# A change to a kernel

A Trainium2 kernel in Tile for eight cores. Each change is traced through the code before it is run; then its result is given, and at the end why.

## The inputs

From the reference program:

~~~python
kernel_name = 'mk_macaron_d1_jaxref_r8_a9ba8a'
_drawn_inputs = setup_float32
def setup_float32(seed: int=0):
    np.random.seed(seed)
    _w = jnp.asarray
    def _L0_attn_setup():
        import jax, jax.numpy as jnp
        import numpy as np
        NUM_HEADS = 16
        key = jax.random.key(0)
        x = jax.random.normal(key, (4, 256, 128), dtype=jnp.float32)
        return {'x': x}
    _L0_attn_in = _L0_attn_setup()
    def _L0_ffn_setup():
        import jax, jax.numpy as jnp
        import numpy as np
        D_MODEL = 128
        NUM_EXPERTS = 8
        TOP_K = 2
        B, S = (4, 256)
        key = jax.random.key(0)
        ks = jax.random.split(key, 7)
        scale_in = 1.0 / np.sqrt(D_MODEL)
        scale_hid = 1.0 / np.sqrt(2 * D_MODEL)
        return {'x': jax.random.normal(ks[0], (B, S, D_MODEL), dtype=jnp.float32), 'Wg': jax.random.normal(ks[1], (D_MODEL, NUM_EXPERTS), dtype=jnp.float32) * scale_in, 'bg': jnp.zeros((NUM_EXPERTS,), dtype=jnp.float32), 'W1': jax.random.normal(ks[2], (NUM_EXPERTS, D_MODEL, 2 * D_MODEL), dtype=jnp.float32) * scale_in, 'b1': jnp.zeros((NUM_EXPERTS, 2 * D_MODEL), dtype=jnp.float32), 'W2': jax.random.normal(ks[3], (NUM_EXPERTS, 2 * D_MODEL, D_MODEL), dtype=jnp.float32) * scale_hid, 'b2': jnp.zeros((NUM_EXPERTS, D_MODEL), dtype=jnp.float32)}
    _L0_ffn_in = _L0_ffn_setup()
    _d = {'L0_attn_x': _L0_attn_in['x'], 'L0_ffn_Wg': _L0_ffn_in['Wg'], 'L0_ffn_bg': _L0_ffn_in['bg'], 'L0_ffn_W1': _L0_ffn_in['W1'], 'L0_ffn_b1': _L0_ffn_in['b1'], 'L0_ffn_W2': _L0_ffn_in['W2'], 'L0_ffn_b2': _L0_ffn_in['b2']}
    _x0 = _d['L0_attn_x']
    _d['L0_attn_x'] = jax.random.normal(jax.random.fold_in(jax.random.key(0), 1), (16, 512, 128), dtype=_x0.dtype)
    del _x0
    return _d
def setup_float32(seed=0):
    import zlib
    import numpy as np
    out = dict(_drawn_inputs(seed))
    spreads = {'L0_ffn_bg': (0.0, 0.1), 'L0_ffn_b1': (0.0, 0.1), 'L0_ffn_b2': (0.0, 0.1)}
    factors = {}
    for name, (base, spread) in spreads.items():
        noise = np.random.default_rng([zlib.crc32(name.encode()), seed]).standard_normal(out[name].shape)
        drawn = base * np.exp(spread * noise) if base else spread * noise
        out[name] = jnp.asarray(drawn.astype(out[name].dtype))
    for name, factor in factors.items():
        out[name] = (out[name] * factor).astype(out[name].dtype)
    return out
def setup_inputs():
    return {k: jnp.asarray(v).astype(jnp.bfloat16) for k, v in setup_float32(0).items()}
~~~

## The kernel

This version passes the check below.

~~~python
import numpy as np
import ml_dtypes
import concourse.bass as bass
from concourse import mybir
BF = mybir.dt.bfloat16
F32 = mybir.dt.float32
AF = mybir.ActivationFunctionType
OP = mybir.AluOpType
AX = mybir.AxisListType
P = 128
NE = 8
NH = 16
SHIFT = 40.0
GUARD = 72.0
WARM = 30
def input_shard_spec():
    return {"L0_attn_x": (("core_a", "core_b", "hbm"), None, None)}
def _constants():
    ident = np.eye(P, dtype=np.float32)
    center = np.eye(P, dtype=np.float32)
    center[P - 1, :] = -1.0
    center[:, P - 1] = 0.0
    mean = np.full((P, P), -1.0 / 512.0, dtype=np.float32)
    last = np.zeros((P, P), dtype=np.float32)
    last[0, P - 1] = 1.0
    d = np.arange(P) % 32
    cols = np.zeros((P, 2), dtype=np.float32)
    cols[:, 0] = np.where(d < 8, GUARD / 0.5, 0.0)
    cols[:, 1] = d == 9
    return np.concatenate([ident, center, mean, last, cols], axis=1).astype(ml_dtypes.bfloat16)
def kernel(tc, ins, outs):
    nc = tc.nc
    x_in, out = ins["L0_attn_x"], outs[0]
    cst_dram = nc.inline_tensor(_constants(), name="cst")
    NCST = P * 4 + 2
    import contextlib
    with contextlib.ExitStack() as es:
        es.enter_context(tc.block(schedule_with_timeline_sim=True))
        cp = es.enter_context(tc.sbuf_pool(name="const", bufs=1))
        wk = es.enter_context(tc.sbuf_pool(name="work", bufs=2))
        sm = es.enter_context(tc.sbuf_pool(name="small", bufs=4))
        ep = es.enter_context(tc.sbuf_pool(name="e", bufs=1))
        ps_z = es.enter_context(tc.psum_pool(name="ps_z", bufs=2))
        ps_f = es.enter_context(tc.psum_pool(name="ps_f", bufs=1))
        ps_m = es.enter_context(tc.psum_pool(name="ps_m", bufs=1))
        dp = es.enter_context(tc.tile_pool(name="dram", bufs=2, space=bass.MemoryType.DRAM))
        sc_es = contextlib.ExitStack()
        ps_sc = sc_es.enter_context(tc.psum_pool(name="ps_sc", bufs=2))
        x0 = cp.tile([P, 4, P], BF, name="x0")
        nc.sync.dma_start(out=x0[:], in_=x_in[0, :, :].rearrange("(p k) d -> p k d", k=4))
        wgr = cp.tile([P, NE], BF, name="wgr")
        nc.sync.dma_start(out=wgr[:], in_=ins["L0_ffn_Wg"][:, :])
        x1in = cp.tile([P, 4, P], BF, name="x1in")
        nc.sync.dma_start(out=x1in[:], in_=x_in[1, :, :].rearrange("(p k) d -> p k d", k=4))
        bgr = cp.tile([1, NE], BF, name="bgr")
        nc.sync.dma_start(out=bgr[:], in_=ins["L0_ffn_bg"][:].rearrange("(o e) -> o e", o=1))
        cst = cp.tile([P, NCST], BF, name="cst")
        nc.scalar.dma_start(out=cst[:], in_=cst_dram[:, :])
        b1r = cp.tile([1, NE * 256], BF, name="b1r")
        nc.scalar.dma_start(out=b1r[:], in_=ins["L0_ffn_b1"][:, :].rearrange("(o e) h -> o (e h)", o=1))
        w1 = cp.tile([P, NE, 256], BF, name="w1")
        for q in range(2):
            nc.scalar.dma_start(out=w1[:, 4 * q : 4 * q + 4, :], in_=ins["L0_ffn_W1"][4 * q : 4 * q + 4, :, :].rearrange("e d h -> d e h"))
        b2 = cp.tile([P, P], BF, name="b2")
        nc.vector.memset(b2[:], 0.0)
        nc.sync.dma_start(out=b2[0:NE, :], in_=ins["L0_ffn_b2"][:, :])
        w2 = cp.tile([P, NE, 2, P], BF, name="w2")
        nc.sync.dma_start(out=w2[:], in_=ins["L0_ffn_W2"][:, :, :].rearrange("e (p c) d -> p e (c d)", c=2))
        xs_in = [x0, x1in]
        eps = cp.tile([P, 1], F32, name="eps")
        nc.vector.memset(eps[:], 1e-5)
        nshift = cp.tile([P, 1], F32, name="nshift")
        nc.vector.memset(nshift[:], -SHIFT)
        mhalf = cp.tile([P, 4, 1], F32, name="mhalf")
        nc.gpsimd.memset(mhalf[:], -0.5)
        ident = cst[:, 0:P]
        center = cst[:, P : 2 * P]
        ones = cst[:, 2 * P : 3 * P]
        lastrow = cst[0:1, 3 * P : 4 * P]
        gcols = cp.tile([P, 2], F32, name="gcols")
        nc.gpsimd.tensor_copy(gcols[:], cst[:, 4 * P : 4 * P + 2])
        hot = cp.tile([P, 1], BF, name="hot")
        nc.gpsimd.memset(hot[:], 1.0)
        ident32 = cp.tile([P, P], F32, name="ident32")
        nc.scalar.copy(ident32[:], ident)
        nc.scalar.preload_act_table_set("natural_log_exp_and_others")
        xa_s, cx_s = [], []
        for i in range(3):
            v = cp.tile([P, 4, P], F32, name=f"xa{i}")
            nc.gpsimd.memset(v[:, :, P - 1 : P], 1.0)
            xa_s.append(v)
            v = cp.tile([P, 4, P], BF, name=f"cx{i}")
            nc.gpsimd.memset(v[:], 0.0)
            cx_s.append(v)
        turn = [0]
        warm = cp.tile([P, 256], BF, name="warm")
        nc.vector.memset(warm[:], 0.0)
        def warm_up(n):
            w = ps_z.tile([P, 256], F32, tag="z", name="w")
            for _ in range(n):
                nc.tensor.matmul(w[:], lhsT=warm[:, 0:P], rhs=warm[:, 0:256], start=True, stop=True)
        def fill(n):
            w = ps_z.tile([P, 512], F32, tag="z", name="w")
            for _ in range(n):
                nc.tensor.matmul(w[:], lhsT=warm[:, 0:P], rhs=cst[:, 0:512], start=True, stop=True)
        wg = cp.tile([P, 2, NE], BF, name="wg")
        def prep_wg():
            t = ps_f.tile([P, NE], F32, tag="f", name="t")
            nc.tensor.matmul(t[:], lhsT=center, rhs=wgr[:], start=True, stop=False)
            nc.tensor.matmul(t[:], lhsT=lastrow, rhs=bgr[:], start=False, stop=True)
            nc.vector.tensor_copy(wg[:, 0, :], t[:])
            nc.vector.tensor_tensor(wg[:, 1, :], t[:], wg[:, 0, :], OP.subtract)
        w1c = cp.tile([P, NE, 2, P], BF, name="w1c")
        def prep_w1():
            for q in range(2):
                t = ps_sc.tile([P, 2, 512], F32, tag="sc", name="t")
                for i in range(2):
                    qq = 2 * q + i
                    nc.tensor.matmul(t[:, i, :], lhsT=center, rhs=w1[:, 2 * qq : 2 * qq + 2, :], start=True, stop=False)
                    nc.tensor.matmul(t[:, i, :], lhsT=lastrow, rhs=b1r[:, qq * 512 : qq * 512 + 512], start=False, stop=True)
                for i in range(2):
                    src = t[:, i, :].rearrange("q (e p c) -> q e c p", c=2, e=2)
                    dst = w1c[:, 4 * q + 2 * i : 4 * q + 2 * i + 2, :, :]
                    nc.scalar.copy(dst, src)
        xm = []
        va = cp.tile([P, 8, 4, 4, 32], BF, name="va")
        xhT = cp.tile([P, 8, 512], BF, name="xhT")
        mus = cp.tile([P, 8], F32, name="mus")
        over = cp.tile([P, 2], BF, name="over")
        def prep_attn_tiles():
            for g in range(4):
                nc.gpsimd.memset(va[:, 2 * g : 2 * g + 2], 0.0)
                nc.gpsimd.memset(va[:, 2 * g : 2 * g + 2, :, :, 8:9], 1.0)
            v = cp.tile([P, 4, 4, 512], BF, name="xm")
            for g in range(4):
                nc.gpsimd.memset(v[:, g], 0.0)
            xm.append(v)
        x1 = [cp.tile([P, 4, P], F32, name=f"x1_{b}") for b in range(2)]
        x2 = [cp.tile([P, 4, P], F32, name=f"x2_{b}") for b in range(2)]
        xo = [cp.tile([P, 4, P], BF, name=f"xo_{b}") for b in range(2)]
        def ln_stats(src, nk, pool_pow=False):
            st = sm.tile([P, nk, 6], F32, tag="st", name="st")
            mv = sm.tile([P, nk, 2], F32, tag="mv", name="mv")
            for k in range(nk):
                nc.vector.bn_stats(st[:, k, :], src[:, k, :])
            for k in range(nk):
                nc.vector.bn_aggr(mv[:, k, :], st[:, k, :])
            rs = sm.tile([P, nk, 1], F32, tag="rs", name="rs")
            if pool_pow:
                nc.gpsimd.tensor_scalar(out=rs[:], in0=mv[:, :, 1:2], scalar1=1e-5, scalar2=None, op0=OP.add)
                nc.gpsimd.tensor_tensor(rs[:], rs[:], mhalf[:, 0:nk, :], OP.pow)
            else:
                nc.scalar.activation(rs[:], mv[:, :, 1:2], AF.Ln, bias=eps[:])
                nc.scalar.activation(rs[:], rs[:], AF.Exp, scale=-0.5)
            return mv, rs
        def ffn_prep(src, tagp, busy=False, bcast=0):
            pool, tag = tagp
            nk = src.shape[1]
            N = nk * P
            mv, rs = ln_stats(src, nk, busy)
            i = turn[0] % 3
            turn[0] += 1
            xa, cx = xa_s[i], cx_s[i]
            for k in range(nk):
                nc.vector.tensor_scalar(out=xa[:, k, 0 : P - 1], in0=src[:, k, 0 : P - 1], scalar1=mv[:, k, 0:1], scalar2=rs[:, k, :], op0=OP.subtract, op1=OP.mult)
            pt = pool.tile([P, N], F32, tag=tag, name="pt")
            for k in range(nk):
                nc.tensor.transpose(pt[:, k * P : k * P + P], xa[:, k, :], ident32[:])
            xT = wk.tile([P, N], BF, tag="xT", name="xT", bufs=4)
            if busy:
                nc.vector.tensor_copy(xT[:], pt[:])
            else:
                nc.scalar.copy(xT[:], pt[:])
            xl = wk.tile([P, N], BF, tag="xl", name="xl")
            nc.vector.tensor_tensor(xl[:], pt[:], xT[:], OP.subtract)
            p = [xT]
            yield p
            lg = pool.tile([P, nk, NE], F32, tag=tag, name="lg")
            for k in range(nk):
                ks = slice(k * P, k * P + P)
                nc.tensor.matmul(lg[:, k, :], lhsT=xT[:, ks], rhs=wg[:, 0, :], start=True, stop=False)
                nc.tensor.matmul(lg[:, k, :], lhsT=xT[:, ks], rhs=wg[:, 1, :], start=False, stop=False)
                nc.tensor.matmul(lg[:, k, :], lhsT=xl[:, ks], rhs=wg[:, 0, :], start=False, stop=True)
            m8 = sm.tile([P, nk, 8], F32, tag="m8", name="m8")
            for k in range(nk):
                nc.vector.max(m8[:, k, :], lg[:, k, :])
            d = sm.tile([P, nk, NE], F32, tag="d", name="d")
            nc.vector.tensor_tensor(d[:], lg[:], m8[:, :, 0:1].to_broadcast([P, nk, NE]), OP.subtract)
            mk = sm.tile([P, nk, NE], F32, tag="mk", name="mk")
            nc.vector.tensor_tensor(mk[:], lg[:], m8[:, :, 1:2].to_broadcast([P, nk, NE]), OP.is_ge)
            ex = sm.tile([P, nk, NE], F32, tag="ex", name="ex")
            nc.scalar.activation(ex[:], d[:], AF.Exp)
            ew = sm.tile([P, nk, NE], F32, tag="ew", name="ew")
            nc.vector.tensor_tensor(ew[:], ex[:], mk[:], OP.mult)
            s = sm.tile([P, nk, 1], F32, tag="s", name="s")
            nc.vector.reduce_sum(s[:], ew[:], axis=AX.X)
            r = sm.tile([P, nk, 1], F32, tag="r", name="r")
            nc.vector.reciprocal(r[:], s[:])
            c32 = wk.tile([P, nk, NE], F32, tag="c32", name="c32", bufs=4)
            nc.vector.scalar_tensor_tensor(out=c32[:], in0=ew[:], scalar=0.5, in1=r[:].to_broadcast([P, nk, NE]), op0=OP.mult, op1=OP.mult)
            nc.vector.tensor_copy(cx[:, 0:nk, 0:NE], c32[:])
            p.extend([cx, c32])
            yield p
            ct = pool.tile([P, N], BF, tag=tag, name="ct")
            for k in range(nk):
                nc.tensor.transpose(ct[:, k * P : k * P + P], cx[:, k, :], ident)
            combT = wk.tile([P, N], BF, tag="combT", name="combT", bufs=4)
            nc.vector.tensor_copy(combT[:], ct[:])
            cb_all = None
            if bcast:
                cd = dp.tile([bcast, N], BF, tag="cd", name="cd")
                nc.gpsimd.dma_start(out=cd[:], in_=combT[NE - bcast : NE, :])
                cb_all = wk.tile([P, bcast, N], BF, tag="cball", name="cball", bufs=1)
                nc.gpsimd.dma_start(out=cb_all[:], in_=cd[:].rearrange("(o e) n -> o (e n)", o=1).to_broadcast([P, bcast * N]))
            p.extend([combT, cb_all])
            yield p
        class Ffn:
            def __init__(self, src, dst, prep, ytag, how, split=False):
                self.src, self.dst, self.prep, self.ytag, self.how = src, dst, prep, ytag, how
                self.nk = src.shape[1]
                self.split = split
                self.N = self.nk * P
                self.y = self.acc = None
                self.base = src
                self.h = {}
                self.xe = {}
            def second(self, out_t, h, e, first, last):
                for k in range(self.nk):
                    for c in range(2):
                        nc.tensor.matmul(out_t[:, k, :], lhsT=h[:, c, k * P : k * P + P], rhs=w2[:, e, c, :], start=(first and c == 0), stop=(last and c == 1), skip_group_check=True)
            def z(self, e, zt, wide, eng, cs=(0, 1)):
                N, nk, how = self.N, self.nk, self.how[e]
                if 0 in cs:
                    self.cb(e)
                    self.h[e] = wk.tile([P, 2, N], BF, tag="h", name="h", bufs=4)
                xe, h = self.xe[e], self.h[e]
                w = 2 if wide else 1
                for c0 in range(0, 2, w):
                    if c0 not in cs:
                        continue
                    z = zt[0].tile([P, w, N], F32, tag=zt[1], name="z", bufs=2)
                    for c in range(w):
                        nc.tensor.matmul(z[:, c, :], lhsT=w1c[:, e, c0 + c, :], rhs=xe[:], start=True, stop=True)
                    hs = h[:, c0 : c0 + w, :]
                    if how == "s":
                        cbs = self.prep[4][:, e - NE + self.prep[4].shape[1], :]
                        nc.vector.scalar_tensor_tensor(out=hs, in0=z[:], scalar=0.0, in1=cbs.unsqueeze(1).to_broadcast([P, w, N]), op0=OP.max, op1=OP.mult)
                    elif eng == "v":
                        nc.vector.tensor_scalar(out=hs, in0=z[:], scalar1=0.0, scalar2=None, op0=OP.max)
                    else:
                        nc.scalar.activation(hs, z[:], AF.Relu)
            def cb(self, e):
                if e in self.xe:
                    return
                N, nk, how = self.N, self.nk, self.how[e]
                xe = self.prep[0]
                if how == "p":
                    cx = self.prep[1]
                    cb = ps_z.tile([P, N], BF, tag="z", name="cb")
                    for k in range(nk):
                        nc.tensor.transpose(cb[:, k * P : k * P + P], cx[:, k, e : e + 1].to_broadcast([P, P]), ident)
                    xt = xe
                    xe = wk.tile([P, N], BF, tag="xse", name="xse", bufs=5)
                    nc.vector.tensor_tensor(xe[:], xt[:], cb[:], OP.mult)
                self.xe[e] = xe
            def s(self, e, yt=None):
                yt = yt or (ps_z, "z")
                nk, how, h = self.nk, self.how[e], self.h.pop(e)
                if how == "a":
                    first = self.acc is None
                    if first:
                        self.acc = wk.tile([P, nk, P], F32, tag="acc", name="acc")
                    ye = yt[0].tile([P, nk, P], F32, tag=yt[1], name="ye")
                    self.second(ye, h, e, True, True)
                    into, self.base = self.acc[:], self.base if first else self.acc[:]
                    for k in range(nk):
                        nc.vector.scalar_tensor_tensor(
                            out=into[:, k, :], in0=ye[:, k, :], scalar=self.prep[2][:, k, e : e + 1],
                            in1=self.base[:, k, :], op0=OP.mult, op1=OP.add)
                    self.base = into
                    return
                if how == "q":
                    ye = yt[0].tile([P, nk, P], F32, tag=yt[1], name="ye")
                    self.second(ye, h, e, True, True)
                    t = wk.tile([P, nk, P], F32, tag="tq", name="tq", bufs=2)
                    for k in range(nk):
                        nc.scalar.activation(t[:, k, :], ye[:, k, :], AF.Identity, scale=self.prep[2][:, k, e : e + 1])
                    q = wk.tile([P, nk, P], F32, tag="qa", name="qa", bufs=1)
                    nc.gpsimd.tensor_tensor(q[:], t[:], self.base, OP.add)
                    self.base = q[:]
                    return
                if self.y is None:
                    self.y = self.ytag[0].tile([P, nk, P], F32, tag=self.ytag[1], name="y")
                    combT = self.prep[3]
                    for k in range(nk):
                        nc.tensor.matmul(self.y[:, k, :], lhsT=combT[:, k * P : k * P + P], rhs=b2[:], start=(k == 0), stop=False, skip_group_check=True)
                self.second(self.y, h, e, False, e == NE - 1)
                if e == NE - 1 and self.split:
                    for k in range(self.nk):
                        nc.vector.tensor_tensor(self.dst[:, k, :], self.y[:, k, :], self.base[:, k, :], OP.add)
                elif e == NE - 1:
                    nc.vector.tensor_tensor(self.dst, self.y[:], self.base, OP.add)
        def attn_prep(b, tagp, tagq):
            pool, tag = tagp
            mv, rs = ln_stats(x1[b], 4, True)
            v = va[:, 4 * b : 4 * b + 4]
            for k in range(4):
                nc.vector.tensor_scalar(
                    out=v[:, :, k, :, 0:8], in0=x1[b][:, k, :].rearrange("p (g r d) -> p g r d", g=4, d=8),
                    scalar1=mv[:, k, 0:1], scalar2=rs[:, k, :], op0=OP.subtract, op1=OP.mult)
            sq = sm.tile([P, 4, 4, 4, 8], F32, tag="sq", name="sq", bufs=1)
            for k in range(4):
                nc.gpsimd.tensor_tensor(sq[:, :, k], v[:, :, k, :, 0:8], v[:, :, k, :, 0:8], OP.mult)
            mu = ps_z.tile([P, 4], F32, tag="z", name="mu")
            for g in range(4):
                for k in range(4):
                    nc.tensor.matmul(mu[:, g : g + 1], lhsT=v[:, g, k].rearrange("p r c -> p (r c)"), rhs=ones[:, 0:1], start=(k == 0), stop=(k == 3))
            nc.vector.tensor_copy(mus[:, 4 * b : 4 * b + 4], mu[:])
            for gg in range(2):
                yield xhT
                pt = (tagp, tagq)[gg][0].tile([P, 2, 512], BF, tag=(tagp, tagq)[gg][1], name="pt")
                for g in range(2):
                    for k in range(4):
                        nc.tensor.transpose(pt[:, g, k * P : k * P + P], v[:, 2 * gg + g, k].rearrange("p r c -> p (r c)"), ident)
                for g in range(2):
                    gi = 4 * b + 2 * gg + g
                    nc.vector.tensor_scalar(out=xhT[:, gi, :], in0=pt[:, g, :], scalar1=mus[:, gi : gi + 1], scalar2=None, op0=OP.add)
            guard(b, sq)
            guard_mean(b)
            yield xhT
        def attn_prep0():
            mv, rs = ln_stats(x1[0], 4)
            yield 0
            v = va[:, 0:4]
            sq = sm.tile([P, 4, 4, 4, 8], F32, tag="sq", name="sq", bufs=1)
            for k in range(4):
                nc.vector.tensor_scalar(
                    out=v[:, :, k, :, 0:8], in0=x1[0][:, k, :].rearrange("p (g r d) -> p g r d", g=4, d=8),
                    scalar1=mv[:, k, 0:1], scalar2=rs[:, k, :], op0=OP.subtract, op1=OP.mult)
                nc.gpsimd.tensor_tensor(sq[:, :, k], v[:, :, k, :, 0:8], v[:, :, k, :, 0:8], OP.mult)
            n2 = sm.tile([P, 68], F32, tag="n2", name="n2", bufs=2)
            n2v = n2[:, 0:64].rearrange("p (g k r) -> p g k r", g=4, k=4)
            def norms(k0, k1):
                for k in range(k0, k1):
                    nc.vector.reduce_sum(n2v[:, :, k, :], sq[:, :, k], axis=AX.X)
            mu = ps_z.tile([P, 4], F32, tag="z", name="mu")
            for g in range(4):
                for k in range(4):
                    nc.tensor.matmul(mu[:, g : g + 1], lhsT=v[:, g, k].rearrange("p r c -> p (r c)"), rhs=ones[:, 0:1], start=(k == 0), stop=(k == 3))
            norms(0, 2)
            nc.vector.tensor_copy(mus[:, 0:4], mu[:])
            nc.vector.scalar_tensor_tensor(out=n2[:, 64:68], in0=mus[:, 0:4], scalar=gcols[:, 0:1], in1=mus[:, 0:4], op0=OP.mult, op1=OP.mult)
            norms(2, 4)
            top = sm.tile([P, 1], F32, tag="top", name="top", bufs=2)
            pts = []
            for gg in range(2):
                pool, tag = ((ps_m, "m"), (ps_z, "z"))[gg]
                pt = pool.tile([P, 2, 512], BF, tag=tag, name="pt")
                for g in range(2):
                    for k in range(4):
                        nc.tensor.transpose(pt[:, g, k * P : k * P + P], v[:, 2 * gg + g, k].rearrange("p r c -> p (r c)"), ident)
                pts.append(pt)
            for g in range(4):
                nc.vector.tensor_scalar(out=xhT[:, g, :], in0=pts[g // 2][:, g % 2, :], scalar1=mus[:, g : g + 1], scalar2=None, op0=OP.add)
                if g == 0:
                    nc.vector.reduce_max(top[:], n2[:], axis=AX.X)
                    yield 1
                    nc.vector.tensor_scalar(out=over[:, 0:1], in0=top[:], scalar1=GUARD, scalar2=None, op0=OP.is_gt)
                if g == 1:
                    yield 2
            yield 3
        n2s, flag = [], []
        def guard(b, sq):
            n2 = sm.tile([P, 68], F32, tag="n2", name="n2", bufs=2)
            nc.vector.reduce_sum(n2[:, 0:64], sq[:].rearrange("p g k r d -> p (g k r) d"), axis=AX.X)
            n2s.append(n2)
        def guard_mean(b):
            n2 = n2s[0]
            mb = mus[:, 4 * b : 4 * b + 4]
            nc.vector.scalar_tensor_tensor(out=n2[:, 64:68], in0=mb, scalar=gcols[:, 0:1], in1=mb, op0=OP.mult, op1=OP.mult)
            top = sm.tile([P, 1], F32, tag="top", name="top", bufs=2)
            nc.vector.reduce_max(top[:], n2[:], axis=AX.X)
            nc.vector.tensor_scalar(out=over[:, b : b + 1], in0=top[:], scalar1=GUARD, scalar2=None, op0=OP.is_gt)
        bias0 = cp.tile([P, 1], F32, name="bias0")
        def hold(tagp):
            t = tagp[0].tile([P, 1], F32, tag=tagp[1], name="t")
            nc.tensor.matmul(t[:], lhsT=ones, rhs=over[:, 0:1], start=True, stop=True)
            nc.vector.tensor_scalar(out=bias0[:], in0=t[:], scalar1=1e30, scalar2=-SHIFT, op0=OP.mult, op1=OP.add)
        def guard_flag(tagp):
            cnt = tagp[0].tile([1, 1], F32, tag=tagp[1], name="cnt")
            for b in range(2):
                nc.tensor.matmul(cnt[:], lhsT=over[:, b : b + 1], rhs=hot[:], start=(b == 0), stop=(b == 1))
            fl = cp.tile([1, 1], mybir.dt.int32, name="fl")
            nc.vector.tensor_copy(fl[:], cnt[:])
            flag.append(fl)
        def true_max():
            rv = nc.values_load(flag[0][0:1, 0:1], min_val=0, max_val=2 * P,
                                skip_runtime_bounds_check_because="a count of partitions, only compared with zero")
            with tc.If(rv > 0, preferred_fallthrough_block=False):
                sa = ep.tile([P, 8, 4, 4, 8], F32, tag="sa", name="sa")
                xq = ep.tile([P, 512], BF, tag="xq", name="xq")
                xi = ep.tile([P, 512], BF, tag="xi", name="xi")
                vi = ep.tile([P, 4, 4, 32], BF, tag="vi", name="vi")
                mi = sm.tile([P, 1], F32, tag="mi", name="mi", bufs=1)
                ex = ep.tile([P, 4, 512], BF, tag="sex", name="ex")
                po = ep.tile([P, 512], F32, tag="po", name="po")
                ai = sm.tile([P, 4, 4, 8], F32, tag="ai", name="ai", bufs=1)
                mx = sm.tile([P, 4, 4], F32, tag="mx", name="mx", bufs=1)
                rd = sm.tile([P, 4, 4, 1], F32, tag="srd", name="srd", bufs=1)
                with tc.For_i(0, 8, 1) as i:
                    nc.vector.tensor_copy(vi[:], va[:, bass.ds(i, 1)].squeeze(1))
                    nc.vector.tensor_copy(xi[:], xhT[:, bass.ds(i, 1), :].squeeze(1))
                    nc.vector.tensor_copy(mi[:], mus[:, bass.ds(i, 1)])
                    for r in range(4):
                        rows = slice(32 * r, 32 * r + 32)
                        for I in range(0, 4, 2):
                            sc = ps_sc.tile([P, 2, 512], F32, tag="sc", name="sc")
                            for j in range(2):
                                nc.tensor.matmul(sc[:, j, :], lhsT=xi[rows, (I + j) * P : (I + j) * P + P], rhs=xi[rows, :], start=True, stop=True)
                            nc.vector.reduce_max(mx[:, I : I + 2, r], sc[:], axis=AX.X)
                    nc.vector.tensor_scalar(out=vi[:, :, :, 9], in0=mx[:], scalar1=-1.0, scalar2=None, op0=OP.mult)
                    nc.vector.tensor_scalar(out=xi[:], in0=xi[:], scalar1=gcols[:, 1:2], scalar2=None, op0=OP.add)
                    pt = ps_m.tile([P, 512], BF, tag="m", name="pt")
                    for k in range(4):
                        nc.tensor.transpose(pt[:, k * P : k * P + P], vi[:, k].rearrange("p r c -> p (r c)"), ident)
                    nc.vector.tensor_scalar(out=xq[:], in0=pt[:], scalar1=mi[:], scalar2=None, op0=OP.add)
                    pv = ps_z.tile([P, 512], F32, tag="z", name="pv")
                    for r in range(4):
                        rows = slice(32 * r, 32 * r + 32)
                        for J in range(0, 4, 2):
                            sc = ps_sc.tile([P, 2, 512], F32, tag="sc", name="sc")
                            for j in range(2):
                                nc.tensor.matmul(sc[:, j, :], lhsT=xi[rows, (J + j) * P : (J + j) * P + P], rhs=xq[rows, :], start=True, stop=True)
                            nc.scalar.activation(ex[:, J : J + 2, :], sc[:], AF.Exp)
                        for j in range(4):
                            nc.tensor.matmul(pv[rows, :], lhsT=vi[:, j, r, :], rhs=ex[:, j, :], start=(j == 0), stop=(j == 3), skip_group_check=True)
                    nc.vector.tensor_copy(po[:], pv[:])
                    pt = ps_m.tile([P, 4, 4, 32], F32, tag="m", name="pt")
                    for k in range(4):
                        nc.tensor.transpose(pt[:, k].rearrange("p r c -> p (r c)"), po[:, k * P : k * P + P], ident32[:])
                    nc.vector.reciprocal(rd[:], pt[:, :, :, 8:9])
                    nc.vector.tensor_tensor(ai[:], pt[:, :, :, 0:8], rd[:].to_broadcast([P, 4, 4, 8]), OP.mult)
                    nc.vector.tensor_copy(sa[:, bass.ds(i, 1)].squeeze(1), ai[:])
                for b in range(2):
                    for k in range(4):
                        dst = x1[b][:, k, :].rearrange("p (g r d) -> p g r d", g=4, d=8)
                        nc.vector.tensor_tensor(dst, sa[:, 4 * b : 4 * b + 4, k], dst, OP.add)
                nc.vector.tensor_copy(x2[0][:, 3, :], x1[0][:, 3, :])
                nc.vector.memset(va[:, :, :, :, 0:8], 0.0)
                nc.vector.memset(xhT[:], 0.0)
        def mask(b, k0, k1):
            for r in range(4):
                rows = slice(32 * r, 32 * r + 32)
                nc.gpsimd.tensor_copy(xm[0][rows, :, r, k0 * P : k1 * P], xhT[rows, 4 * b : 4 * b + 4, k0 * P : k1 * P])
        def score(sc_ap, b, h, J, n0, n1, full):
            g, r = h // 4, 32 * (h % 4)
            xh = xhT[:, 4 * b : 4 * b + 4]
            if full:
                nc.tensor.matmul(sc_ap, lhsT=xm[0][:, g, h % 4, J * P : J * P + P], rhs=xh[:, g, n0 * P : n1 * P], start=True, stop=True)
            else:
                nc.tensor.matmul(sc_ap, lhsT=xh[r : r + 32, g, J * P : J * P + P], rhs=xh[r : r + 32, g, n0 * P : n1 * P], start=True, stop=True)
        def attn(b, res, rt):
            a3 = ep.tile([P, 4, 4, 4, P], BF, tag="a3", name="a3", bufs=2)
            a20 = [ep.tile([P, 4, 4, P], BF, tag=f"a20_{g}", name="a20") for g in range(4)]
            a1 = ep.tile([P, 4, 2, 4, P], BF, tag="a1", name="a1")
            t3 = ep.tile([P, 4, 3, 4, P], BF, tag="t3", name="t3")
            t2 = ep.tile([P, 4, 2, 4, P], BF, tag="t2", name="t2")
            t1 = ep.tile([P, 4, 1, 4, P], BF, tag="t1", name="t1")
            bias = bias0 if b == 0 else nshift
            def blk(J, I, h):
                g, r = h // 4, h % 4
                u, v = 2 * (g // 2) + r // 2, 2 * (r % 2) + g % 2
                if J == 3:
                    return a3[:, g, I, r, :]
                if J == 2 and I <= 2:
                    return a20[g][:, I, r, :]
                if J == 0 and I == 0:
                    return a20[g][:, 3, r, :]
                if J == 1 and I <= 1:
                    return a1[:, u, I, v, :]
                if I == 3:
                    return t3[:, g, J, r, :]
                if I == 2:
                    return t2[:, g, J, r, :]
                return t1[:, u, 0, v, :]
            res.append(blk)
            for u in range(NH // 2):
                sc = ps_sc.tile([P, 2, 4, P], F32, tag="sc", name="sc")
                for q in range(2):
                    score(sc[:, q, :, :], b, 2 * u + q, 3, 0, 4, u >= rt)
                if b == 0 and u == 0:
                    hold(Z)
                g, r = u // 2, 2 * (u % 2)
                nc.scalar.activation(a3[:, g, :, r : r + 2, :].rearrange("p i h c -> p h i c"), sc[:], AF.Exp, bias=bias[:])
                if u % 2 == 1:
                    nc.sync.dma_start_transpose(out=t3[:, g].rearrange("p i h c -> p (i h) c"), in_=a3[:, g, 0:3].rearrange("p i h c -> p (i h c)"))
                yield u
            for u in range(NH // 2):
                sc = ps_sc.tile([P, 2, 4, P], F32, tag="sc", name="sc")
                for q in range(2):
                    score(sc[:, q, 0:3, :], b, 2 * u + q, 2, 0, 3, True)
                    score(sc[:, q, 3, :], b, 2 * u + q, 0, 0, 1, True)
                g, r = u // 2, 2 * (u % 2)
                nc.scalar.activation(a20[g][:, :, r : r + 2, :].rearrange("p i h c -> p h i c"), sc[:], AF.Exp, bias=bias[:])
                if u % 2 == 1:
                    nc.sync.dma_start_transpose(out=t2[:, g].rearrange("p i h c -> p (i h) c"), in_=a20[g][:, 0:2].rearrange("p i h c -> p (i h c)"))
                yield u
            for u in range(NH // 4):
                sc = ps_sc.tile([P, 4, 2, P], F32, tag="sc", name="sc")
                hb = (u // 2) * 8 + (u % 2) * 2
                for gg in range(2):
                    for q in range(2):
                        score(sc[:, 2 * q + gg, :, :], b, hb + 4 * gg + q, 1, 0, 2, True)
                nc.scalar.activation(a1[:, u].rearrange("p i h c -> p h i c"), sc[:], AF.Exp, bias=bias[:])
                nc.sync.dma_start_transpose(out=t1[:, u].rearrange("p i h c -> p (i h) c"), in_=a1[:, u, 0].rearrange("p h c -> p (h c)"))
                yield u
        def attn_pv(b, blk, I, tagp):
            pv = tagp[0].tile([P, NH, 16], F32, tag=tagp[1], name="pv")
            for q in range(4):
                for h in range(4 * q, 4 * q + 4):
                    for j in range(4):
                        nc.tensor.matmul(pv[:, h, 0:9], lhsT=blk(j, I, h), rhs=va[:, 4 * b + h // 4, j, h % 4, 0:9], start=(j == 0), stop=(j == 3))
                if q < 3:
                    yield q
            rd = sm.tile([P, NH, 1], F32, tag="rd", name="rd")
            if b == 0:
                nc.vector.tensor_scalar(out=rd[:], in0=pv[:, :, 8:9], scalar1=1e-30, scalar2=None, op0=OP.max)
                nc.vector.reciprocal(rd[:], rd[:])
            else:
                nc.vector.reciprocal(rd[:], pv[:, :, 8:9])
            at = sm.tile([P, NH, 8], F32, tag="at", name="at")
            nc.vector.tensor_tensor(at[:], pv[:, :, 0:8], rd[:].to_broadcast([P, NH, 8]), OP.mult)
            nc.vector.tensor_tensor(x2[b][:, I, :], at[:].rearrange("p h d -> p (h d)"), x1[b][:, I, :], OP.add)
            yield 3
        def gather(every, b, k0, k1):
            n = (k1 - k0) * P
            src = xo[b][:, k0:k1, :].rearrange("p k d -> p (k d)")
            dst = every[:, :, b, k0 * P : k1 * P]
            with tc.collective(replica_groups=[list(range(8))], shared_outs=[dst], sems=1) as cc:
                (recv,) = cc.sems
                inc = cc.remote_dma_broadcast_einops(dst, src, remote_sem=recv, repeat="R p f -> S p R f")
                cc.wait_inc(recv, inc, acquire=[dst])
            nc.sync.dma_start(out=out[:, :, :].rearrange("(r b) (p k) d -> p b r k d", b=2, k=4)[:, b, :, k0:k1, :], in_=dst)
        F, M, Z, SC = (ps_f, "f"), (ps_m, "m"), (ps_z, "z"), (ps_sc, "sc")
        hp = tc.high_priority
        def run(g, n=99):
            r = None
            for _ in range(n):
                v = next(g, None)
                if v is None:
                    return r
                r = v
            return r
        def hrun(g, n=99):
            with hp():
                return run(g, n)
        p0, p1 = ffn_prep(xs_in[0][:], M), ffn_prep(xs_in[1][:], F, bcast=3)
        f = Ffn(xs_in[0][:], x1[0][:], run(p0, 1), M, "aapppppp", split=True)
        prep_wg()
        prep_w1()
        warm_up(WARM)
        blks = []
        with tc.manual_schedule(engines={mybir.EngineType.PE}):
            hrun(p0, 1)
            f.z(0, SC, False, "a")
            f.z(1, SC, True, "a")
            f1 = Ffn(xs_in[1][:], x1[1][:], run(p1, 1), F, "pppppsss")
            with hp():
                f.cb(2)
                f.cb(3)
            f.s(0, M)
            f.s(1, SC)
            f.z(2, SC, True, "a")
            hrun(p0, 1)
            run(p1, 1)
            f.cb(4)
            for e in range(3, NE):
                f.z(e, SC, True, "a")
                f.s(e - 1)
                if e + 2 < NE:
                    f.cb(e + 2)
                if e == 5:
                    run(p1, 1)
                if e == 6:
                    f1.cb(0)
            f1.cb(1)
            f1.cb(2)
            f.s(7)
            prep_attn_tiles()
        with tc.manual_schedule(engines={mybir.EngineType.PE, mybir.EngineType.Activation, mybir.EngineType.DVE}):
            f1.z(0, SC, True, "a")
            f1.z(1, SC, True, "a")
            pa = attn_prep0()
            run(pa, 1)
            f1.cb(3)
            f1.s(0)
            f1.z(2, SC, True, "a")
            f1.cb(4)
            f1.s(1)
            f1.z(3, SC, True, "a")
            run(pa, 1)
            f1.z(4, SC, True, "a")
            at = attn(0, blks, 4)
            run(pa, 1)
            run(at, 1)
            run(pa)
            f1.s(2)
            mask(0, 3, 4)
            mask(0, 0, 3)
        with tc.manual_schedule(engines={mybir.EngineType.PE}):
            pa = attn_prep(1, F, M)
            for u in range(20):
                if u > 0:
                    run(at, 1)
                if u in (2, 4, 6):
                    f1.z(4 + u // 2, Z, False, "v")
                if u in (1, 3, 5, 7, 8):
                    f1.s({1: 3, 3: 4, 5: 5, 7: 6, 8: 7}[u])
                if u == 9:
                    fill(1)
                if 14 <= u < 17:
                    hrun(pa, 1)
                if u == 10:
                    pv3 = attn_pv(0, blks[0], 3, M)
                if 10 <= u < 14:
                    hrun(pv3, 1)
                if u == 17:
                    pv2 = attn_pv(0, blks[0], 2, F)
                if u >= 17:
                    hrun(pv2, 1)
                if u == 18:
                    guard_flag(Z)
            fill(2)
        true_max()
        with tc.manual_schedule(engines={mybir.EngineType.PE}):
            mask(1, 3, 4)
            mask(1, 0, 3)
            at = attn(1, blks, 2)
            pv0, pv1, pv3 = attn_pv(0, blks[0], 0, F), attn_pv(0, blks[0], 1, F), None
            for u in range(20):
                run(at, 1)
                if u == 0:
                    fill(4)
                if u == 1:
                    hrun(pv2, 1)
                if 2 <= u < 6:
                    hrun(pv0, 1)
                if u in (7, 9, 11, 12):
                    hrun(pv1, 1)
                if u == 7:
                    pc = ffn_prep(x2[0][:, 2:4, :], M, busy=True)
                    fc = Ffn(x2[0][:, 2:4, :], xo[0][:, 2:4, :], hrun(pc, 1), M, "aaaaaaap")
                if u == 8:
                    fc.z(0, Z, True, "v")
                if u == 9:
                    hrun(pc, 1)
                    fc.z(1, Z, True, "v")
                if u == 11:
                    fc.s(0, M)
                if u == 12:
                    fc.cb(2)
                if u == 13:
                    fc.s(1, M)
                    fc.z(2, Z, True, "v")
                if u == 14:
                    hrun(pc, 1)
                    fc.cb(3)
                    pv3 = attn_pv(1, blks[1], 3, F)
                if u in (14, 16, 18):
                    hrun(pv3, 1)
                if u in (15, 17, 19):
                    e = (u - 11) // 2
                    fc.s(e)
                    fc.z(e + 1, Z, True, "v")
                    fc.cb(e + 2)
                if u == 18:
                    pd = ffn_prep(x2[0][:, 0:2, :], Z, busy=True)
                    fd = Ffn(x2[0][:, 0:2, :], xo[0][:, 0:2, :], hrun(pd, 1), None, "aaaaaaap")
            sc_es.close()
            ps_t = es.enter_context(tc.psum_pool(name="ps_t", bufs=1))
            A, B, ZZ = (ps_t, "pa"), (ps_t, "pb"), (ps_t, "zz")
            fd.ytag = A
            pa = ffn_prep(x2[1][:, 2:4, :], B)
            pb = ffn_prep(x2[1][:, 0:2, :], A)
            pvs = [pv3, None] + [g for I in (2, 0, 1) for g in [attn_pv(1, blks[1], I, F)] * 4 + [None] * 2]
            seq = [(fc, 5), (fc, 6), (fc, 7)] + [(fd, e) for e in range(NE)]
            i = 0
            while i < len(seq):
                for _ in range(2):
                    g = pvs.pop(0) if pvs else None
                    if g:
                        hrun(g, 1)
                if i == 0 or i == 4:
                    hrun(pd, 1)
                if i == 6:
                    fa = Ffn(x2[1][:, 2:4, :], xo[1][:, 2:4, :], hrun(pa, 1), B, "aaaaaaap")
                    seq += [(fa, e) for e in range(NE)]
                if i == 7 or i == 11:
                    hrun(pa, 1)
                if i == 13:
                    fb = Ffn(x2[1][:, 0:2, :], xo[1][:, 0:2, :], hrun(pb, 1), A, "aaaaaaap")
                    seq += [(fb, e) for e in range(NE)]
                if i == 14 or i == 18:
                    hrun(pb, 1)
                g, e = seq[i]
                if i + 2 < len(seq):
                    seq[i + 2][0].cb(seq[i + 2][1])
                if i + 1 < len(seq):
                    seq[i + 1][0].z(seq[i + 1][1], ZZ, True, "a")
                g.s(e)
                i += 1
        every = ep.tile([P, 8, 2, 512], BF, tag="a3", name="every", bufs=2)
        gather(every, 0, 0, 4)
        gather(every, 1, 2, 4)
        gather(every, 1, 0, 2)
~~~

## The check

Each version is built for the chip and then run in the instruction-level simulator with its race detector on. The run must end, and the outputs must be finite and agree with the reference within bounds. A version can fail by a data race, a semaphore race, a deadlock, NaN or inf, wrong values, a read of memory that it has not written, or a refusal by the build. The simulator fills memory that was never written with NaN and refuses most reads of bytes that still belong to an earlier tile. Tile gives a tile its slot at its first write; tiles of one tag take their slots in the order in which the code first writes them, while other ready work may be reordered; a deadlock over slots is found when the kernel is built.

## Change 1, to the kernel above

~~~diff
--- before.py
+++ after.py
@@ -675,7 +675,7 @@
                     fc.cb(e + 2)
                 if u == 18:
                     pd = ffn_prep(x2[0][:, 0:2, :], Z, busy=True)
-                    fd = Ffn(x2[0][:, 0:2, :], xo[0][:, 0:2, :], hrun(pd, 1), None, "aaaaaaap")
+                    fd = Ffn(x2[0][:, 0:2, :], xo[0][:, 0:2, :], hrun(pd, 1), None, "qaaaaaap")
             sc_es.close()
             ps_t = es.enter_context(tc.psum_pool(name="ps_t", bufs=1))
             A, B, ZZ = (ps_t, "pa"), (ps_t, "pb"), (ps_t, "zz")
@@ -693,7 +693,7 @@
                 if i == 0 or i == 4:
                     hrun(pd, 1)
                 if i == 6:
-                    fa = Ffn(x2[1][:, 2:4, :], xo[1][:, 2:4, :], hrun(pa, 1), B, "aaaaaaap")
+                    fa = Ffn(x2[1][:, 2:4, :], xo[1][:, 2:4, :], hrun(pa, 1), B, "qaaaaaap")
                     seq += [(fa, e) for e in range(NE)]
                 if i == 7 or i == 11:
                     hrun(pa, 1)
~~~

### Trace

1. Diff, in order. Hunk 1: `fd`'s `how` string becomes "qaaaaaap"; expert 0 of `fd` takes the "q" branch of `s`, which touches PSUM tag "z", new SBUF tags "tq" (bufs=2) and "qa" (bufs=1), ACT and GpSimd. Hunk 2: the same for `fa`. `fb` and `fc` keep "aaaaaaap". No earlier string holds a "q", so both tags are new to the build.

2. Does `z` or `cb` treat "q" differently? `cb` branches only on `how == "p"`, so `xe = self.prep[0]`, which is xT. `z` branches on "s"; with eng "a" it reaches `nc.scalar.activation(hs, z[:], AF.Relu)`. That is the path of "a"; h is [P,2,256].

3. Is `self.prep[2]` present at `s(0)`? The list is [xT], then [xT, cx, c32]. `fd` is made at u=18 with one step; i=0 runs the second. `seq` is fc 5, 6, 7, then fd 0 at i=3, so `fd.s(0)` comes after c32 exists. `fa` is made at i=6, its second step is at i=7, and `fa.s(0)` is at index 3+8=11. At i=11 `hrun(pa, 1)` precedes it with the third step. c32 was written either way.

4. Legality. ye is [P,2,128] fp32, 1 KiB, one bank, in `ps_z`. ACT reads `ye[:, k, :]` with `scale=self.prep[2][:, k, e : e + 1]`, a [P,1] fp32 SBUF operand; the Trainium skill's ScalarE page allows per-partition scale operands. Identity is a filler function of the table sets, so no wrong table arises. GpSimd then runs `nc.gpsimd.tensor_tensor(q[:], t[:], self.base, OP.add)`: t, q and x2 are all SBUF, so the rule that GpSimd cannot touch PSUM is kept. All shapes are [P,2,128] fp32.

5. Does the sum survive the hand-over to expert 1? After "q", `self.base = q[:]` while `self.acc` is still None. At e=1 `first` is True, acc is allocated, and `self.base if first` keeps q, so acc = ye1*c1 + q = ye1*c1 + ye0*c0 + x2. From e=2 base is acc. At e=7 `self.y[:] + self.base` is written to dst. The residual is counted once and expert 0 once; the b2 term still enters through combT. Values agree with the "a" path up to fp32 rounding.

6. Can the single "qa" slot lock up? q of `fd` is read by DVE at `fd.s(1)` (i=4) and never after, since base becomes acc. `fa`'s q is first written at i=11. Its GpSimd write waits for the i=4 reads, and those depend on nothing of `fa`. "tq" has two slots for two tiles. PE order is manual; ye's "z" slot is released by two ACT reads that need only c32 and a free t. "acc" is first written in the order f, fc, fd, fa, fb as before. No cycle appears.

7. Ordering: ACT writes t, GpSimd reads t and writes q, DVE reads q. All are tile accesses, so Tile generates the semaphores; ACT's and PE's use of ye's bank is likewise a tracked pair.

8. Space, since two tags are new. Const, bytes per partition padded to 32: 2048 (x0, x1in) + 1056 (cst) + 4096*4 (b1r, w1, w2, w1c) + 256 + 512 + 6144 + 3072 + 512 + 8192*2 + 16384 + 4096*2 + 2048 + 12 small ones of 32 = 73376.
Work before: xT 4096, xl 2048, c32 512, combT 4096, cball 3072, h 8192, xse 5120, acc 4096 = 31232. New: tq 2*1024 + qa 1024 = 3072, giving 34304.
Small: 640 (st, mv, rs) + 2560 (m8, d, mk, ex, ew) + 256 + 2048 (sq) + 576 + 64 + 672 (mi, ai, mx, srd) + 256 + 2048 = 9120.
e: a3 32768, a20 16384, a1 8192, t3 12288, t2 8192, t1 4096, sa 4096, xq/xi/vi 3072, sex 4096, po 2048 = 95232.

9. Total 73376+34304+9120+95232 = 212032. The Trainium skill's SBUF page gives about 208 KiB usable, about 212,800 bytes. The margin is about 800 bytes: it fits on the printed tiles. Whether the builder keeps further bytes for constants is not printed.

10. PSUM: no new tag; ye uses "z" as under "a", so bank totals are unchanged.

11. Weighing: no ordering, value or lifetime fault was found. The riskiest new access is expert 1's DVE read of q, closed by `self.base if first else self.acc[:]`. The remaining doubt is a build refusal for space, with about 800 bytes to spare. Forecast: the version passes.

Verdict before the run: it passes the check (chance of passing: 82 in 100).

### Result

The version passed the check.

## Why change 1 passed

A near version deadlocked:

~~~text
concourse.bass_interp.DeadlockException: Deadlock detected!
Tile qa_1968 (needed by I-1969, InstTensorTensor from kernel.py::289) is waiting for a slot of tag 'qa' (without tag= or offset=, a tile's tag is its name) of pool 'work' (bufs=1); all of that tag's slots are held by qa_1915.
Tile ye_2113 (needed by I-2114, InstMatmult from kernel.py::230) is waiting for a slot of tag 'z' of pool 'ps_z' (bufs=2); all of that tag's slots are held by ye_2013, ye_2043.
If the tiles on a line above must be live at the same time, raise bufs= for their tag or give some of them another tag.
[cut]
~~~

From that version to this one:

~~~diff
--- before.py
+++ after.py
@@ -676,5 +676,5 @@
                 if u == 18:
                     pd = ffn_prep(x2[0][:, 0:2, :], Z, busy=True)
-                    fd = Ffn(x2[0][:, 0:2, :], xo[0][:, 0:2, :], hrun(pd, 1), None, "qqaaaaap")
+                    fd = Ffn(x2[0][:, 0:2, :], xo[0][:, 0:2, :], hrun(pd, 1), None, "qaaaaaap")
             sc_es.close()
             ps_t = es.enter_context(tc.psum_pool(name="ps_t", bufs=1))
@@ -694,10 +694,10 @@
                     hrun(pd, 1)
                 if i == 6:
-                    fa = Ffn(x2[1][:, 2:4, :], xo[1][:, 2:4, :], hrun(pa, 1), B, "qqaaaaap")
+                    fa = Ffn(x2[1][:, 2:4, :], xo[1][:, 2:4, :], hrun(pa, 1), B, "qaaaaaap")
                     seq += [(fa, e) for e in range(NE)]
                 if i == 7 or i == 11:
                     hrun(pa, 1)
                 if i == 13:
-                    fb = Ffn(x2[1][:, 0:2, :], xo[1][:, 0:2, :], hrun(pb, 1), A, "qqaaaaap")
+                    fb = Ffn(x2[1][:, 0:2, :], xo[1][:, 0:2, :], hrun(pb, 1), A, "aaaaaaap")
                     seq += [(fb, e) for e in range(NE)]
                 if i == 14 or i == 18:
~~~

The single slot of `q = wk.tile([P, nk, P], F32, tag="qa", name="qa", bufs=1)` was the easiest place to break. `self.base = q[:]` keeps that tile live until the next expert of the same `Ffn` reads it. Here that expert is an "a": `self.base if first else self.acc[:]` reads q while DVE writes `acc`, another tag. `self.base` then becomes `acc`, so q has no later reader. `fd`'s q is last read at i=4, and `fa`'s is first written at i=11.

The near version's "qqaaaaap" made expert 1 a "q" as well. Its `nc.gpsimd.tensor_tensor(q[:], t[:], self.base, OP.add)` reads the old q as `self.base` and writes a new qa tile. The old slot cannot be freed until that instruction has read it, and the instruction cannot start without a slot. The message fits this: qa_1968, needed by the InstTensorTensor I-1969, waits while qa_1915 holds the only slot; that I-1969 reads qa_1915 follows from the code. Likely this is `fd`, whose experts come before `fa`'s and `fb`'s in `seq`. The blocked ye_2113 is likely a follow-on.

The deciding rule, a tile that is read to make its successor needs a second slot, follows from the code's `bufs=1` and is confirmed by the message.

On a chip. No chip run of this version is shown, and a pass in the simulator leaves that open.

The trace in hindsight. The forecast was right. Step 6 decided it, with step 5: the only reader of q is expert 1, which writes `acc`, and `fa`'s q follows seven trips later. The recount agrees: 73376 + 34304 + 9120 + 95232 = 212032, which leaves about 800 bytes below about 212,800. The pass settles the space doubt of step 9, which rested on builder bytes not printed; the build found room. It also settles the lock question of step 6 for this version's strings. The trace did not name what two consecutive "q" experts would do, though step 6's reasoning covers the one-"q" case fully.

To carry over. When a chained accumulator tile comes from a tag with `bufs=1`, check that the next link reads it into a different tag; a link that reads the old tile while writing a new one of the same tag needs two slots.
